# A change to a kernel

A Trainium2 kernel in raw Bass. Each change is traced through the code before it is run; then its result is given, and at the end why.

## The inputs

From the reference program:

~~~python
kernel_name = 'mk_flamingo_gated_d4_seqx_r4_8a89f1'
~~~

The reference program's inputs, by name, type and shape:

~~~text
x: float32 [8, 256, 256]
ctx_768: float32 [8, 256, 192]
mask_BxS_bk0: bool [8, 256]
g_xattn: float32 [4]
g_ffn: float32 [4]
L0_xattn_Wv: float32 [128, 256]
L0_xattn_bv: float32 [128]
L0_xattn_Wt: float32 [128, 192]
L0_xattn_bt: float32 [128]
L0_ffn_router_w: float32 [8, 256]
L0_ffn_router_b: float32 [8]
L0_ffn_w1: float32 [8, 256, 1024]
L0_ffn_b1: float32 [8, 1024]
L0_ffn_w2: float32 [8, 1024, 256]
L0_ffn_b2: float32 [8, 256]
L0_ffn_gamma: float32 [256]
L0_ffn_beta: float32 [256]
L1_xattn_Wq: float32 [256, 256]
L1_xattn_Wkv: float32 [512, 192]
L1_ffn_Wg: float32 [8, 256]
L1_ffn_W1: float32 [8, 682, 256]
L1_ffn_W2: float32 [8, 682, 256]
L1_ffn_W3: float32 [8, 256, 682]
L2_xattn_w_q: float32 [256, 1024]
L2_xattn_w_k: float32 [192, 1024]
L2_xattn_w_v: float32 [192, 1024]
L2_xattn_w_o: float32 [1024, 256]
L2_xattn_b_o: float32 [256]
L2_ffn_gate_w: float32 [8, 256]
L2_ffn_gate_bias: float32 [8]
L2_ffn_w1: float32 [8, 256, 256]
L2_ffn_w3: float32 [8, 256, 256]
L2_ffn_w2: float32 [8, 256, 256]
L2_ffn_sw1: float32 [512, 256]
L2_ffn_sw3: float32 [512, 256]
L2_ffn_sw2: float32 [256, 512]
L3_xattn_Wq: float32 [256, 256]
L3_xattn_bq: float32 [256]
L3_xattn_Wk: float32 [192, 256]
L3_xattn_bk: float32 [256]
L3_xattn_Wv: float32 [192, 256]
L3_xattn_bv: float32 [256]
L3_xattn_Wo: float32 [256, 256]
L3_xattn_bo: float32 [256]
L3_ffn_g_info: float32 [12, 2, 256]
L3_ffn_W_qkv: float32 [256, 768]
L3_ffn_W_proj: float32 [256, 256]
L3_ffn_b_proj: float32 [256]
~~~

## The kernel

This version passes the check below. Parts that the changes do not touch are left out, as marked.

~~~python
from collections import defaultdict
from contextlib import ExitStack
import concourse.bass as bass
from concourse import mybir
F32 = mybir.dt.float32
U8 = mybir.dt.uint8
I32 = mybir.dt.int32
F32R = mybir.dt.float32r
ALU = mybir.AluOpType
ACT = mybir.ActivationFunctionType
AXX = mybir.AxisListType.X
RMAX = bass.bass_isa.ReduceOp.max
P = 128
B, S, D = 8, 256, 256
T = S // P
NT = B * T
DC = D // P
CTX, CK = 192, 96
NH = 16
HV = 128
# ... lines 21 to 27 stand in the diff
F1T = -(-F1 // P)
F2 = 256
NE = 8
NREG = 5
# ... lines 32 to 38 left out
class Attn:
    def __init__(self, name, d, qscale, proj=False, bias=False, mask=False, clip=False, split=False):
        self.name, self.d, self.qscale = name, d, qscale
        self.proj, self.bias, self.mask, self.clip, self.split = proj, bias, mask, clip, split
# ... lines 43 to 47 left out
        self.ones = self.vs > d
        self.kdim, self.kt = (P, DC) if split else (CK, 2)
        self.units = NH + (1 if split else 0)
        self.qjobs = self.groups // 2
        self.vjobs = T * self.width // 512
        self.kjobs = self.qjobs + (1 if split else 0)
        self.jobs = [0, 1, 2, 5, 6] if d == 16 else [j % 7 for j in range(12)]
# ... lines 55 to 73 left out
L3F = Attn("l3f", 16, 0.25, proj=True, split=True)
class Mix:
    def __init__(self, name, f, ring, parts, slots, shared):
        self.name, self.f, self.ring, self.parts, self.slots, self.shared = name, f, ring, parts, slots, shared
        self.ft = -(-f // P)
        self.first = NBLK if shared else 0
        self.jobs = [tuple(range(shared))] * self.first + [(shared + k,) for k in range(NE + DYN)]
        self.sets = shared + NE + DYN
        self.tiles = [[(w, h) for w in job for h in range(self.ft)] for job in self.jobs]
        self.a0 = [sum(len(t) for t in self.tiles[:k]) for k in range(len(self.jobs) + 1)]
        self.job_of = [k for k, t in enumerate(self.tiles) for _ in t]
        self.base = defaultdict(int)
        self.total = {"lg": B, "gd": 1, "ga": 1, "rk": 1, "mk": 1, "sl": 1, "dy": 1, "sc": 16 * 2 * NT,
                      "wh": parts * self.sets, "ws": parts * self.sets,
                      "tp": len(self.jobs), "xh": 2 * len(self.jobs), "xl": len(self.jobs), "y": 2 * len(self.jobs),
                      "yo": 2 * len(self.jobs)}
        for n in ("a", "sil", "prod", "hid"):
            self.total[n] = self.a0[-1]
# ... lines 92 to 96 left out
        for q in range(ring):
            for part in range(parts):
                self.total[f"w{q + ring * part}"] = 16 * len(range(q, self.sets, ring))
    def loaded(self, w, part):
        q = f"w{w % self.ring + self.ring * part}"
        return q, self.base[q] + 16 * (w // self.ring + 1)
    def rows_in(self, k):
        q, n = f"xg{(k - self.first) % 2}", (k - self.first) // 2
# ... lines 105 to 121 left out
class Chain:
# ... lines 123 to 128 left out
    def leave(self, n):
        assert self.k == self.per, f"{self.sem}: {self.k} increments in the body, {self.per} said"
        self.total += n * self.per
        self.base, self.k = self.total, 0
    def link(self, ins):
        self.k += 1
        ins.then_inc(self.sem, 1)
        self.eng.wait_ge(self.sem, self.base + self.k)
def build(nc, a, out, layers=8):
    ctx = ExitStack()
    with ctx:
        def sb(name, shape, dt=F32):
            return ctx.enter_context(nc.sbuf_tensor(name, shape, dt))
# ... lines 142 to 146 left out
        bank = [ctx.enter_context(nc.psum_tensor(f"bank{k}", [P, 512], F32)) for k in range(8)]
        x = sb("x", [P, NT, D])
        ident = sb("ident", [P, P])
        ones = sb("ones", [P, P])
# ... lines 151 to 206 left out
        def weights(e, s, w, part=None):
            flat = e[:, :, :].rearrange("p u w -> p (u w)")
            o, size, up = w % s.ring * expert_size(s.f), expert_size(s.f), expert_size(s.f) - s.ft * D
            return flat[:, slice(o, o + size) if s.parts == 1 else slice(o, o + up) if part == 0 else slice(o + up, o + size)]
        def expert(s, w):
            f = s.f
            full, part = f // P * P, DC * P if f % P else 0
            n, cuts = DC * full, []
            for e in (ewh, ewl):
                o = w % s.ring * expert_size(f)
                e = e[:, :, :].rearrange("p u w -> p (u w)")[:, o:o + expert_size(f)]
                cuts.append((e[:, 0:n].rearrange("p (c f) -> p c f", c=DC),
                             e[:, n:2 * n].rearrange("p (c f) -> p c f", c=DC),
                             e[:, 2 * n:2 * n + part].rearrange("p (c f) -> p c f", c=DC) if part else None,
                             e[:, 2 * n + part:expert_size(f)].rearrange("p (c f) -> p c f", c=-(-f // P))))
            return cuts
        ARENA = 16 * S + T * NH * 64 + (3 + 8) * 512 + 8 * S
        arena = under("arena", [P, ARENA])
        split = sb("split", [P, ARENA], F32R)
        xn = sb("xn", [P, T, D])
# ... lines 227 to 230 left out
        def cut(n):
            o[0] += n
            return arena[:, o[0] - n:o[0]]
# ... lines 234 to 242 left out
        xt2 = arena[:, ARENA - DC * S:ARENA].rearrange("p (c s) -> p c s", c=DC)
        xtb = [xt, xt2]
        sq = [arena[:, k * 512:(k + 1) * 512] for k in range(2)]
        gprod = arena[:, 1024:1536]
        ssq, ssg, inv, inv2 = (arena[:, 2048 + k * NT * NH:2048 + (k + 1) * NT * NH] for k in range(4))
        hid0 = arena[:, 0:F0 // P * S].rearrange("p (c s) -> p c s", s=S)
        class Room:
            pass
        rooms = {}
# ... lines 252 to 259 stand in the diff
            if s.shared:
                halves = [arena[:, n + 2048 + k * 512:n + 2560 + k * 512] for k in range(4)]
                seconds, r.all = arena[:, n + 1024:n + 2048], arena[:, n:n + NT * D]
            else:
                halves = [arena[:, n + 1024:n + 1536]] + [w13[:, k * 512:k * 512 + 512] for k in range(3)]
                seconds, r.all = w13[:, 1536:2560], arena[:, 0:NT * D]
            r.rows = [t.rearrange("p (t d) -> p t d", d=D) for t in (arena[:, n:n + 1024], seconds)]
            r.all = r.all.rearrange("p (t d) -> p t d", d=D)
            r.y = [t.rearrange("p (t d) -> p t d", d=D) for t in halves]
            r.back = arena[:, 0:2 * NT * D].rearrange("p (t d) -> p t d", d=D)
        assert o[0] <= ARENA, (o[0], ARENA)
        scr = sb("scr", [P, NT * NE * NE])
        sil = [sb(f"sil{k}", [P, 512]) for k in range(2)]
        sc = sil + [scr[:, 512:1024]]
        evens = sb("evens", [P, 2])
        even = sb("even", [P, 2])
        tmp = scr[:, 0:D]
        z = scr[:, D:2 * D]
# ... lines 278 to 281 left out
        idle = sb("idle", [P, 3])
        pidle = sb("pidle", [P, 1])
        norms = sb("norms", [P, 2 * T])
        diag = probT[0][:, 0:T * P].rearrange("p (t q) -> p t q", t=T)
# ... lines 286 to 291 stand in the diff
        dynf = sb("dynf", [P, 2, NE])
        dyni = sb("dyni", [P, 2, NE], I32)
        ebase = sb("ebase", [P, 4, NE])
        more = sb("more", [P, 4, NE])
        lg = sb("lg", [P, NT, NE]); sel = sb("sel", [P, NT, NE]); gm = sb("gm", [P, NT])
# ... lines 297 to 305 left out
        def xnb(b, t):
            return xn[:, t, :] if b == 0 else on[t][:, :]
        names = ("x_in", "w0_in", "w0f_in", "att_in", "consts", "tanh", "phase", "out_done", "w3_in", "w2a_in", "w2b_in",
                 "xn", "xnT", "xt", "rq", "rd", "zero")
# ... lines 310 to 313 left out
        for s in (L2X, L3X, L3F):
            ph[s.name] = group(s.name, "ct", "q", "k", "v", "qc", "kc", "vc", "s", "mx", "e", "pT", "pTc", "pv",
                               "oc", "dve",
                               *(("y", "yr") if s.proj else ()),
                               *(("z",) if s.ones else ("pn", "psum")),
                               *(("on", "onT", "oT") if s.ones and s.proj else ()),
                               *(("cols", "mrow", "mrowc", "xs", "reg") if s.split else ()))
        l0x = group("l0x", "fin", "ct", "vt", "vtc", "dots", "dg", "rows", "dve")
        l0f = group("l0f", "yc", "h", "hc", "y", "dve")
        mo = group("mo", "lg", "gd", "ga", "rk", "mk", "sl", "dy", "sc", "gt0", "gt1", "gt2", "gt3",
                   "w0", "w1", "w2", "w3", "w4", "wh", "ws", "xg0", "xg1", "ys0", "ys1", "tp", "xh", "xl",
                   "a", "sil", "prod", "hid", "y", "yo", "dve")
        L2F.base.update(L1F.total)
        sm = group("sim", "q", "sq", "qc", "prod", "sums", "sqrt", "dve", "pool")
        taken = {"ct": (l0x["ct"], 16 * B), "cs": (l0x["fin"], 1 + B), "xs": (l0x["vt"], B), "ws": (l0x["vtc"], 4 * B),
                 "qs": (l0x["dots"], B), "ks": (l0x["dg"], B), "st": (l0x["rows"], B),
                 "s": (l0f["h"], B * (F0 // P)), "e": (l0f["hc"], B * (F0 // P)), "oc": (l0f["yc"], B),
                 "pv": (l0f["y"], B * T), "ones": (g["x_in"], 16), "pl0": (g["w0_in"], 16 * 6),
# ... lines 332 to 352 left out
        def entered(name, n):
            return n + (n_phase[name] - 1) * B
        @block.sync
        def _(sp):
# ... lines 357 to 369 left out
            def load_set(s, w, src):
                n = w - s.shared
# ... lines 372 to 379 left out
                for part in range(s.parts):
                    cols = slice(0, expert_size(s.f)) if s.parts == 1 else (slice(0, up), slice(up, expert_size(s.f)))[part]
                    sp.dma_start(weights(ew, s, w, part), src[:, cols]).then_inc(mo[s.loaded(w, part)[0]], 16)
            def first_experts(s, src):
                sp.wait_ge(g["phase"], n_phase[s.name] - 1 - (1 if s.shared else 0))
                for w in range(s.ring):
                    load_set(s, w, src)
            def experts(s, src):
                m, r, at = mo, rooms[s.name], s.base
                def block(k):
                    e = k - s.first
# ... lines 391 to 393 left out
                def rows_for(k):
                    e = k - s.first
                    if e == 0:
                        sp.wait_ge(m["sc"], at["sc"] + 16 * 2 * NT)
                        if s.shared:
                            sp.wait_ge(m["tp"], at["tp"] + s.first)
                    if e == NE - 2:
                        sp.wait_ge(m["dy"], at["dy"] + 1)
                    if e >= 2:
# ... lines 403 to 415 stand in the diff
                                sp.wait_ge(m["y"], at["y"] + 2 * k + 2)
                                load_set(s, w + s.ring, src)
                    if e >= 0:
                        to = block(k)
# ... lines 420 to 423 left out
            def packing(s):
                m = ph[s.name]
                sp.wait_ge(g["phase"], n_phase[s.name] - 1)
                for b in range(3):
                    for j in range(2):
                        r0 = 64 * j + s.top
                        sp.dma_start(kpack[b][r0:r0 + 2, :, :].bitcast(F32), ones[0:32, :]).then_inc(m["ones"], 16)
# ... lines 431 to 441 left out
                def rows_of(pack, hl, parts, done):
                    for j in range(2):
                        for slot, part in enumerate(parts):
                            r0 = 64 * j + 16 * slot
                            sp.dma_start(pack[r0:r0 + 16, :, :].bitcast(F32), hl[:, part, j, :].bitcast(F32))\
                                .then_inc(done, 16)
                context(0)
                for n in range(-2, B):
# ... lines 450 to 453 left out
                    if n + 2 < B:
# ... lines 455 to 457 left out
                        rows_of(kpack[(n + 2) % 3], khl, (0, 0, 1), m[f"pl{(n + 2) % 3}"])
                        sp.wait_ge(m["qs"], s.base["qs"] + 2 * n + 6)
                        rows_of(qpack[(n + 2) % 3], qhl, (0, 1, 0), m[f"pl{(n + 2) % 3}"])
# ... lines 461 to 479 left out
        def _(pool):
            nc.gpsimd.memset(ident[:, :], 0.0).then_inc(g["consts"], 1)
            nc.gpsimd.memset(ones[:, :], 1.0).then_inc(g["consts"], 1)
            nc.gpsimd.memset(tri[:, :, :], 1.0).then_inc(g["consts"], 1)
            nc.gpsimd.memset(regm[:, :], 0.0).then_inc(g["consts"], 1)
            nc.gpsimd.memset(mrow[:, :, :], 0.0).then_inc(g["consts"], 1)
            nc.gpsimd.memset(mregq[:, :], 0.0).then_inc(g["consts"], 1)
            nc.gpsimd.memset(selw[:, :], 0.0).then_inc(g["consts"], 1)
            nc.gpsimd.memset(hm[:, :, :], 0.0).then_inc(g["consts"], 1)
            nc.gpsimd.memset(bm[:, :], 0.0).then_inc(g["consts"], 1)
            nc.gpsimd.memset(rsel[:, :], 0.5).then_inc(g["consts"], 1)
            nc.gpsimd.memset(wcol[:, :], 1.0).then_inc(g["consts"], 1)
            nc.gpsimd.memset(mhalf[:, :], -0.5).then_inc(g["consts"], 1)
            nc.gpsimd.memset(even[:, :], 0.0).then_inc(g["consts"], 1)
            nc.gpsimd.memset(minus1[:, :], -1.0).then_inc(g["consts"], 1)
            pool.wait_ge(g["consts"], 14)
            for k in range(2):
                for base in (0, 64):
                    r0 = base + 32 * k
                    nc.gpsimd.memset(even[r0:r0 + 32, k:k + 1], 1.0).then_inc(g["consts"], 1)
            done = [18]
            def select(t, fill, base, pattern, cm, op=ALU.not_equal):
                pool.wait_ge(g["consts"], done[0])
                nc.gpsimd.affine_select(out=t, in_=t, compare_op=op, fill=fill, base=base,
                                        pattern=pattern, channel_multiplier=cm).then_inc(g["consts"], 1)
                done[0] += 1
# ... lines 506 to 512 left out
            pool.wait_ge(g["consts"], done[0])
            nc.gpsimd.memset(hm[:, :, :], 1.0).then_inc(g["consts"], 1)
            done[0] += 1
# ... lines 516 to 518 left out
                select(bm[:, :], 1.0, -NH * r, [[-1, NH]], 1)
            select(rsel[:, :], 0.0, 0, [[-NH, P]], 1, ALU.is_ge)
            select(rsel[:, :], 0.0, NH - 1, [[NH, P]], -1, ALU.is_ge)
            select(wcol[:, :], 0.5, -NREG, [[0, 1]], 1, ALU.is_ge)
            pool.wait_ge(g["consts"], done[0])
# ... lines 524 to 535 stand in the diff
                     (gam[:, :], a["gamma"].partition_broadcast(P)), (bet[:, :], a["beta"].partition_broadcast(P)),
                     (mask_u8[:, :], a["mask"].partition_broadcast(P))]
            loads += [(raw1[:, 0, :, :], a["wq_l1x"]), (raw1[0:CK, 1, :, :], a["wk_l1x"]),
                      (raw1[0:CK, 2, :, :], a["wv_l1x"])]
# ... lines 540 to 562 left out
            def split_packed(s):
# ... lines 564 to 568 left out
                for dst, r, w in ((wqs16, P, 0), (wks16, CK, 1), (wvs16, CK, 2)):
                    nc.gpsimd.tensor_tensor(dst[:, 1, :, :], raw1[0:r, w, :, :], dst[:, 0, :, :], ALU.subtract)\
                        .then_inc(m["ws"], 1)
            def packing(s):
                m = ph[s.name]
                pool.wait_ge(g["phase"], n_phase[s.name] - 1)
                def parts(dst, src, done, k):
                    nc.gpsimd.tensor_copy(dst[:, 0, :, :], src).then_inc(m[done], 1)
                    pool.wait_ge(m[done], s.base[done] + 2 * k + 1)
                    nc.gpsimd.tensor_tensor(dst[:, 1, :, :], src, dst[:, 0, :, :], ALU.subtract).then_inc(m[done], 1)
# ... lines 579 to 604 left out
            def mixture(s):
                m, r, at = mo, rooms[s.name], s.base
                def split_set(w):
                    for part in range(s.parts):
                        q, n = s.loaded(w, part)
                        k = w * s.parts + part
                        whole, low, high = (weights(t, s, w, part) for t in (ew, ewl, ewh))
                        pool.wait_ge(m[q], n)
                        nc.gpsimd.tensor_copy(high, whole).then_inc(m["wh"], 1)
                        pool.wait_ge(m["wh"], at["wh"] + k + 1)
                        nc.gpsimd.tensor_tensor(low, whole, high, ALU.subtract).then_inc(m["ws"], 1)
# ... lines 616 to 621 stand in the diff
                pool.wait_ge(m["sl"], at["sl"] + 1)
                for t in range(NT):
                    for w in range(2):
                        nc.gpsimd.indirect_dma_start(
# ... lines 626 to 629 left out
                if not s.shared:
                    for sem_, jobs, pairs in (("w2b_in", 14, later2[2:4]), ("w2a_in", 15, later2[0:2])):
                        pool.wait_ge(m["y"], at["y"] + 2 * jobs)
# ... lines 633 to 641 left out
                if not s.shared:
                    for dst, src in later:
                        pool.dma_start(dst, src).then_inc(g["w3_in"], 16)
            for name in run:
# ... lines 646 to 664 left out
                else:
# ... lines 666 to 670 left out
                    def normalise(n, ahead):
                        for h in range(NH):
# ... lines 673 to 677 left out
                            nc.gpsimd.tensor_tensor(p3, p3, esum[:, h, :].rearrange("p (t o) -> p t o", o=1)
                                                    .broadcast_to([P, T, S]), ALU.mult).then_inc(m["pn"], 1)
# ... lines 680 to 686 left out
        def _(dve):
# ... lines 688 to 706 left out
            def all_stats(ch, m, first=B - 1):
                for n in range(first, B):
# ... lines 709 to 715 left out
            def normalise(n, b):
                for t in range(T):
                    r = bass.ds(n * T + t, 1)
                    ts(xnb(b, t), x[:, n * T + t, :], mva[:, r, 0], rstda[:, r],
                       ALU.subtract, ALU.mult).then_inc(g["xn"], 1)
            def add_to_x(n, t, branch, scalar):
                return stt(x[:, n * T + t, :], branch, scalar, x[:, n * T + t, :], ALU.mult, ALU.add)
            def similarity():
# ... lines 724 to 734 left out
                def step(n, b, first, last):
                    if not last:
                        if not first:
                            dve.wait_ge(g["xnT"], n)
                        normalise(n + 1, 1 - b)
                    if not first:
# ... lines 741 to 772 left out
            def attention(s, gi):
# ... lines 774 to 790 left out
                def front(n):
                    dve.wait_ge(g["rd"], m["asked"] + n + 1)
                    dve.wait_ge(g["xnT"], entries(s.name, n))
                    for t in range(T):
                        ts(xn[:, t, :], x[:, n * T + t, :], mv[:, t, 0:1], rstd[:, t:t + 1],
                           ALU.subtract, ALU.mult).then_inc(g["xn"], 1)
# ... lines 797 to 895 left out
                def finish(n):
                    for t in range(T):
                        dve.wait_ge(m["y"], n * T + (t + 1 if s.ones else T))
# ... lines 899 to 933 left out
            def packing(s, gi):
# ... lines 935 to 947 left out
                def normal(n):
# ... lines 949 to 952 left out
                    for t in range(T):
                        ts(xn[:, t, :], x[:, n * T + t, :], mv[:, t, 0:1], rstd[:, t:t + 1],
                           ALU.subtract, ALU.mult).then_inc(g["xn"], 1)
# ... lines 956 to 960 left out
                def maxima(n, c):
# ... lines 962 to 968 left out
                    for t in range(T):
                        ins = tt(nmhl[:, c, t, :, 1, :], nmf[:, c, t, :, :], nmhl[:, c, t, :, 0, :], ALU.subtract)
                    ins.then_inc(m["nh"], 1)
                def queries(n):
# ... lines 973 to 976 left out
                    tt(qf[:, :, :], bank[6 + b][:, :].rearrange("p (k s) -> p k s", k=2),
                       mask_u8[:, n * S:(n + 1) * S].rearrange("p (o s) -> p o s", o=1).broadcast_to([P, 2, S]),
                       ALU.mult).then_inc(m[f"mf{b}"], 1)
                def outputs(n):
                    for t in range(T):
# ... lines 982 to 985 left out
                        ch.link(tt(tmp.rearrange("p (h e) -> p h e", h=NH), z4[:, :, 0:16],
                                   recs[:, t, :].rearrange("p (h o) -> p h o", o=1).broadcast_to([P, NH, 16]),
# ... lines 988 to 1015 left out
            def mixture(s, gi):
# ... lines 1017 to 1019 left out
                for t in range(NT):
                    ts(r.all[:, t, :], x[:, t, :], mva[:, t, 0:1], rstda[:, t:t + 1], ALU.subtract, ALU.mult)\
                        .then_inc(g["xn"], 1)
                dve.wait_ge(m["lg"], at["lg"] + B)
                full = [P, NT, NE]
                gmv = gm[:, :].rearrange("p (t o) -> p t o", o=1)
                ch.link(V.tensor_copy(lg[:, :, :], bank[0][:, 0:NT * NE].rearrange("p (t e) -> p t e", t=NT)))
                ch.link(V.tensor_reduce(gm[:, :], lg[:, :, :], AXX, ALU.max))
                ch.link(tt(sel[:, :, :], lg[:, :, :], gmv.broadcast_to(full), ALU.subtract))
                V.memset(idle[:, 0:1], 0.0).then_inc(m["gd"], 1)
                if s.shared:
# ... lines 1031 to 1033 left out
                    ch.link(tt(sel[:, :, :], sel[:, :, :], gmv.broadcast_to(full), ALU.mult))
                    ch.link(tt(lg[:, :, :], sel[:, :, :],
                               gb2[:, :].rearrange("p (o e) -> p o e", o=1).broadcast_to(full), ALU.add))
                rank = scr[:, 0:NT * NE * NE].rearrange("p (t e j) -> p t e j", e=NE, j=NE)
                four = [P, NT, NE, NE]
                of_e = lg[:, :, :].rearrange("p t (e o) -> p t e o", o=1).broadcast_to(four)
                of_j = lg[:, :, :].rearrange("p t (o j) -> p t o j", o=1).broadcast_to(four)
                lower = tri[:, :, :].rearrange("p (o e) j -> p o e j", o=1).broadcast_to(four)
# ... lines 1042 to 1045 left out
                ch.link(V.tensor_reduce(lg[:, :, :], rank, AXX, ALU.add))
                ch.link(tt(lg[:, :, :], lg[:, :, :], larger[:, :, :], ALU.add))
                ch.link(ts(larger[:, :, :], lg[:, :, :], 0.5, None, ALU.is_lt))
                ch.link(ts(lg[:, :, :], lg[:, :, :], 1.5, None, ALU.is_lt))
                V.memset(idle[:, 0:1], 0.0).then_inc(m["mk"], 1)
                ch.link(tt(second[:, :, :], lg[:, :, :], larger[:, :, :], ALU.subtract))
                both = (larger, second)
                if not s.shared:
                    dve.wait_ge(m["ga"], at["ga"] + 1)
                ch.link(tt(sel[:, :, :], sel[:, :, :], lg[:, :, :], ALU.mult))
                if not s.shared:
                    ch.link(V.tensor_reduce(gm[:, :], sel[:, :, :], AXX, ALU.add))
                    ch.link(V.reciprocal(gm[:, :], gm[:, :]))
                    ch.link(tt(sel[:, :, :], sel[:, :, :], gmv.broadcast_to(full), ALU.mult))
# ... lines 1060 to 1067 stand in the diff
                for w in range(2):
                    ins = V.tensor_reduce(slf[:, w, :], part[w], AXX, ALU.add)
                ch.link(ins)
# ... lines 1071 to 1077 stand in the diff
                square = [P, NE, NE]
                e3 = lambda t: t.rearrange("p (o e) -> p o e", o=1).broadcast_to(square)
                d3 = lambda t: t.rearrange("p (d o) -> p d o", o=1).broadcast_to(square)
                p3 = [scr[:, 512 + k * NE * NE:512 + (k + 1) * NE * NE].rearrange("p (d e) -> p d e", e=NE) for k in range(3)]
# ... lines 1082 to 1084 left out
                ch.link(tt(value, ebase[:, 1, :], start, ALU.subtract))
                ch.link(tt(p3[0], e3(end), d3(ebase[:, 2, :]), ALU.is_le))
                ch.link(tt(p3[1], e3(start), d3(ebase[:, 2, :]), ALU.is_le))
                ch.link(tt(p3[1], p3[1], p3[0], ALU.subtract))
                ch.link(tt(p3[2], e3(value), d3(ebase[:, 2, :]), ALU.add))
# ... lines 1090 to 1092 left out
                ch.link(stt(value, dynf[:, 0, :], NE - 0.5, ebase[:, 3, :], ALU.is_gt, ALU.mult))
# ... lines 1094 to 1097 left out
                for w in range(2):
                    ch.link(tt(part[w], sel[:, :, :], both[w][:, :, :], ALU.mult))
                    ch.link(V.tensor_reduce(gw[:, w, :], part[w], AXX, ALU.add))
                def low_part(k):
                    high, low = r.xt[k % 2]
                    for c in range(DC):
                        dve.wait_ge(m["xh"], at["xh"] + 2 * k + c + 1)
                        ins = tt(low[:, c, :], bank[6 + c][:, :], high[:, c, :], ALU.subtract)
                    ins.then_inc(m["xl"], 1)
# ... lines 1107 to 1118 stand in the diff
                low_part(0)
                low_part(1)
                hidden(0, 0)
                for k in range(len(s.jobs)):
                    for i in range(1, len(s.tiles[k])):
                        hidden(k, i)
                    if k + 2 < len(s.jobs):
                        low_part(k + 2)
                    if k + 1 < len(s.jobs):
                        hidden(k + 1, 0)
                    if k < s.first:
# ... lines 1130 to 1142 left out
                if not s.shared:
                    L2F.base["dve"] = at["dve"] + ch.k
                V.memset(idle[:, 0:1], 0.0).then_inc(g["phase"], 1)
            def guide():
# ... lines 1147 to 1153 left out
                ch.link(tt(q16(qg[:, :]), q16(qg[:, :]),
                           ss[:, 0:NH].rearrange("p (h o) -> p h o", o=1).broadcast_to([P, NH, 16]), ALU.mult))
                by_head = lambda t: t.rearrange("p (h e) -> p h e", e=16)
                def step(n, b, first, last):
# ... lines 1158 to 1162 left out
                    tt(gprod.rearrange("p (t d) -> p t d", t=T), bank[b][:, :].rearrange("p (t d) -> p t d", t=T),
                       qg[:, :].rearrange("p (o d) -> p o d", o=1).broadcast_to([P, T, D]), ALU.mult)                        .then_inc(sm["prod"], 1)
                    dve.wait_ge(sm["prod"], n + 1)
# ... lines 1166 to 1180 left out
                nreg = scr[:, 0:NT]
                t0 = scr[:, NT:2 * NT]
                t1 = scr[:, 2 * NT:3 * NT]
# ... lines 1184 to 1190 left out
                assert ch.base + ch.k == SIM_STEPS_BEFORE, ch.base + ch.k
# ... lines 1192 to 1205 left out
            dve.wait_ge(g["consts"], g["n_consts"])
# ... lines 1207 to 1226 left out
        def _(act):
# ... lines 1228 to 1234 left out
            def similarity():
                turned("l0x", 0)
                def step(n, b, first, last):
# ... lines 1238 to 1336 left out
            def packing(s):
# ... lines 1338 to 1344 left out
                def turned(n):
                    if n > 0:
                        act.wait_ge(m["xs"], s.base["xs"] + 2 * n)
                    ins, done = evict("xT", n, xt[:, :, :], halves)
                    ins.then_inc(done, 1)
                def keys(n):
                    if n > 0:
                        act.wait_ge(m["ks"], s.base["ks"] + 2 * n)
                    ins, done = evict("k", n, kf[:, :, :], halves)
                    ins.then_inc(done, 1)
                def values(n):
                    ins, done = evict("v", n, v16[n % 3][:, :, :].rearrange("p t (h e) -> p t h e", h=NH)[:, :, :, 0:16],
                                      lambda t: t[:, :].rearrange("p (t h e) -> p t h e", t=T, h=NH))
                    ins.then_inc(done, 1)
                def maxima(n, c):
                    if n > 0:
                        act.wait_ge(m[f"nl{c}{(n - 1) % 2}"], 32 * ((n - 1) // 2 + 1))
                    ins, done = evict(f"m{c}", n, nmT[c][:, :], lambda t: t[0:16, 0:S])
                    ins.then_inc(done, 1)
# ... lines 1364 to 1393 left out
            def mixture(s):
                m, r, at = mo, rooms[s.name], s.base
                for n in range(B):
                    if n >= 2:
                        act.wait_ge(m["lg"], at["lg"] + n - 1)
# ... lines 1399 to 1405 left out
                def silu(k, i):
                    n = s.a0[k] + i
                    rr = hidden_rows(s.f, s.tiles[k][i][1])
                    act.wait_ge(m["a"], at["a"] + n + 1)
                    if n >= 2:
                        act.wait_ge(m["prod"], at["prod"] + n - 1)
                    A(sil[n % 2][rr, :], bank[n % 2][0:rr.stop - rr.start, :], ACT.Silu).then_inc(m["sil"], 1)
# ... lines 1413 to 1431 left out
            def guide():
                turned("sim", 0)
                def step(n, b, first, last):
                    if not last:
                        turned("sim", n + 1, 1 - b)
                    act.wait_ge(sm["prod"], n + 1)
# ... lines 1438 to 1447 left out
            act.wait_ge(g["consts"], g["n_consts"])
            act.dma_start(table.rearrange("b s d -> (b s) d").rearrange("(p k) d -> p k d", p=P),
                          mrow[:, 0:1, :].broadcast_to([P, BLOCKS * 512 // P, D])).then_inc(g["zero"], 16)
# ... lines 1451 to 1463 left out
        def _(pe):
            mm, tr = nc.tensor.matmul, nc.tensor.transpose
# ... lines 1466 to 1470 left out
            def turn(name, n, b=0, first_bank=6):
                pe.wait_ge(g["xn"], entered(name, n) * T + T)
# ... lines 1473 to 1533 left out
            def attention(s):
# ... lines 1535 to 1539 left out
                def front(n):
                    pe.wait_ge(g["xn"], entered(s.name, n) * T + T)
# ... lines 1542 to 1613 left out
                def turn_probs(n, k):
                    pe.wait_ge(m["e" if s.ones else "pn"], n * U + k + 1)
# ... lines 1616 to 1672 left out
                def outputs(n):
                    if s.split:
                        pe.wait_ge(m["xs"], n * 2 + 2)
                        mm(bank[7][:, 0:D], rsel[0:NX, :], onx[0:NX, :], start=True, stop=True).then_inc(m["reg"], 1)
# ... lines 1677 to 1730 left out
            def packing(s):
# ... lines 1732 to 1737 left out
                def turned(n):
                    pe.wait_ge(g["xn"], entered(s.name, n) * T + T)
                    to, done = room("xT", n)
# ... lines 1741 to 1743 left out
                    ins.then_inc(done, 1)
                def keys(n):
                    pe.wait_ge(m["cs"], s.base["cs"] + 2 * n + 2)
                    to, done = room("k", n)
# ... lines 1748 to 1751 left out
                    ins.then_inc(done, 1)
                def values_of(n):
                    to, done = room("v", n)
# ... lines 1755 to 1758 left out
                    ins.then_inc(done, 1)
                def queries(n):
                    pe.wait_ge(m["xs"], s.base["xs"] + 2 * n + 2)
                    to, done = room("q", n)
# ... lines 1763 to 1766 left out
                    ins.then_inc(done, 1)
                def maxima(n, c):
                    pe.wait_ge(m["nh"], s.base["nh"] + 2 * n + c + 1)
                    to, done = room(f"m{c}", n)
# ... lines 1771 to 1773 left out
                    ins.then_inc(done, 1)
                def heads_of(n, h):
                    i = n * NH + h
                    ahead = 0 <= n + 1 < B
                    if ahead:
# ... lines 1779 to 1785 left out
                        for t in range(T):
                            ins = mm(bank[h % 2][:, t * S:(t + 1) * S], q[rows, r, t * P:(t + 1) * P], k[rows, r, :],
                                     start=True, stop=True)
                        ins.then_inc(m["s"], 1)
                    if 0 <= n < B:
                        if h % 8 == 0:
                            pe.wait_ge(m[f"nl{h // 8}{n % 2}"], 32 * (n // 2 + 1))
                        if n == 0 and h == 0:
                            pe.wait_ge(m["ones"], s.base["ones"] + 16 * 6)
# ... lines 1795 to 1799 left out
                        for t in range(T):
                            ins = mm(bank[2 + h % 2][:, t * S:(t + 1) * S], k[rows, r, t * P:(t + 1) * P], q[rows, r, :],
                                     start=True, stop=True)
                        ins.then_inc(m["st"], 1)
                def values(n, gr):
# ... lines 1805 to 1811 left out
                    for kt in range(T):
                        for j in range(4):
                            h = gr * 4 + j
                            ins = mm(bank[4 + gr // 2][j * 32:j * 32 + s.vs, gr % 2 * S:(gr % 2 + 1) * S],
# ... lines 1816 to 1819 left out
                def outputs(n, t):
                    pe.wait_ge(m["oc"], s.base["oc"] + 2 * n + 2)
                    to, done = room(f"z{t}", n)
                    for gr in range(4):
                        ins = tr(to[:, gr * P:(gr + 1) * P], oT16[:, gr, t * P:(t + 1) * P], ident[:, :])
                    ins.then_inc(done, 1)
# ... lines 1826 to 1848 left out
            def mixture(s, wg):
                m, r, at = mo, rooms[s.name], s.base
                name = s.name
                def logits(n):
                    pe.wait_ge(g["xt"], entries(name, n) + 1)
                    for t in range(T):
                        for c in range(DC):
                            ins = mm(bank[0][:, (n * T + t) * NE:(n * T + t + 1) * NE], xtb[n % 2][:, c, t * P:(t + 1) * P],
                                     wg[:, c, :], start=c == 0, stop=c == DC - 1)
                    ins.then_inc(m["lg"], 1)
                for n in range(B):
                    pe.wait_ge(g["xn"], entered(name, n) * T + T)
# ... lines 1861 to 1864 left out
                            ins = tr(bank[6 + n % 2][:, c * S + t * P:c * S + (t + 1) * P],
                                     r.all[:, n * T + t, c * P:(c + 1) * P], ident[:, :])
                    ins.then_inc(g["xnT"], 1)
                    if n > 0:
# ... lines 1869 to 1881 stand in the diff
                        src = r.all[:, 4 * k:4 * k + 4, :]
                    else:
                        q, n = s.rows_in(k)
                        pe.wait_ge(m[q], n)
                        src = r.rows[(k - s.first) % 2]
# ... lines 1887 to 1894 left out
                def up(k, i):
                    w, h = s.tiles[k][i]
                    n = s.a0[k] + i
                    w1, w2, ends, _ = zip(*expert(s, w))
                    if h == 0:
                        pe.wait_ge(m["ws"], at["ws"] + w * s.parts + 1)
# ... lines 1901 to 1907 stand in the diff
                            ins = mm3(bank[b + n % 2][:, :], [t[:, c, w0:w0 + P] for t in wt],
                                      [t[:, c, :] for t in r.xt[k % 2]], c == 0, c == DC - 1)
                    ins.then_inc(m["a"], 1)
                def down(k):
                    pe.wait_ge(m["ws"], at["ws"] + (s.jobs[k][-1] + 1) * s.parts)
                    pe.wait_ge(m["hid"], at["hid"] + s.a0[k + 1])
                    for i in range(2):
                        if k > 0:
                            pe.wait_ge(m["yo"], at["yo"] + 2 * k - 1 + i)
                        for j in range(2):
                            q = 2 * i + j
# ... lines 1919 to 1925 stand in the diff
                turned(1)
                up(0, 0)
                for k in range(len(s.jobs)):
                    for i in range(1, len(s.tiles[k])):
                        up(k, i)
                    if k + 2 < len(s.jobs):
                        turned(k + 2)
                    if k + 1 < len(s.jobs):
                        up(k + 1, 0)
                    down(k)
            def guide():
                turn("sim", 0)
                def step(n, b, first, last):
# ... lines 1939 to 1942 left out
                    if not first:
                        pe.wait_ge(sm["qc"], n)
                    for t in range(T):
                        for c in range(DC):
                            ins = mm(bank[b][:, t * D:(t + 1) * D], xtb[b][:, c, t * P:(t + 1) * P], wqs[:, c, :],
# ... lines 1948 to 1950 left out
            pe.wait_ge(g["consts"], g["n_consts"])
# ... lines 1952 to 1969 left out
def kernel(**inputs):
# ... lines 1971 to 1983 left out
    def per_expert(w1, w2, w3):
        f = w1.shape[0]
        full, end, half = f // P * P, f % P, P // 2
        down = np.zeros((-(-f // P) * P, D), w1.dtype)
        down[0:full] = w3.T[0:full]
        parts = [rows(w1[0:full].T, DC), rows(w2[0:full].T, DC)]
        if end:
            ends = np.zeros((P, D), w1.dtype)
            ends[0:end], ends[half:half + end] = w1[full:], w2[full:]
            down[full + half:full + half + end] = w3.T[full:]
# ... lines 1994 to 1999 left out
    shared = [(n["L2_ffn_sw1"][F2 * e:F2 * e + F2], n["L2_ffn_sw3"][F2 * e:F2 * e + F2],
               n["L2_ffn_sw2"][:, F2 * e:F2 * e + F2]) for e in range(2)]
    we2 = np.stack([per_expert(n["L2_ffn_w1"][e], n["L2_ffn_w3"][e], n["L2_ffn_w2"][e]) for e in range(NE)]
                   + [per_expert(*t) for t in shared])
# ... lines 2004 to 2036 left out
~~~

## The check

Each version is built for the chip and then run in the instruction-level simulator with its race detector on. The run must end, and the outputs must be finite and agree with the reference within bounds. A version can fail by a data race, a semaphore race, a deadlock, NaN or inf, wrong values, a read of memory that it has not written, or a refusal by the build. The simulator fills memory that was never written with NaN and refuses most reads of bytes that still belong to an earlier tile. The race detector takes semaphore waits and drains, with what follows from them, as order. Queue order serves between TensorE's matmuls and transposes, except in the row-tile case below; on another engine it does not order a compute instruction's write after an earlier compute instruction's read, whatever the distance. It also counts as data races, when nothing orders them, two engines on one PSUM bank and 32-partition quadrant, reads included; two matmuls from different row tiles of one tiling mode into one bank and quadrant; and two Pool instructions in which different Q7 cores both read or both write the same 16 partitions, the cores being counted from each operand's start partition. A wait on an engine's compute instruction covers its earlier compute instructions. Most reads of SBUF or PSUM bytes last written under another tensor's name are refused, padding included.

## Change 1, to the kernel above

~~~diff
--- before.py
+++ after.py
@@ -21,7 +21,6 @@
 F0 = 1024
 F1 = 682
 NBLK = NT * P // 512
-N_CONSTS = 69
 DYN = 7
 XROWS = 2048
 BLOCKS = 8 * XROWS // 512 + 8
@@ -252,8 +251,8 @@
         for s in (L1F, L2F):
             r = rooms[s.name] = Room()
             n = s.slots * 1024
-            r.hid = [(split[:, k * 1024:k * 1024 + 512], split[:, k * 1024 + 512:k * 1024 + 1024],
-                      arena[:, k * 1024 + 512:k * 1024 + 1024]) for k in range(s.slots)]
+            r.hid = [(split[:, k * 1024:k * 1024 + 512], split[:, k * 1024 + 512:k * 1024 + 1024])
+                     for k in range(s.slots)]
             r.xt = [[split[:, n + k * 2048 + w * 1024:n + k * 2048 + w * 1024 + 1024].rearrange("p (c s) -> p c s", c=DC)
                      for w in range(2)] for k in range(2)]
             n += 4096
@@ -286,6 +285,8 @@
         mhalf = sb("mhalf", [P, 2 * NH]); minus1 = sb("minus1", [P, T])
         strict = sb("strict", [P, P])
         second = sb("second", [P, NT, NE])
+        upto = sb("upto", [P, NE, NT])
+        within = sb("within", [P, NE, NT])
         gw = sb("gw", [P, 2, NT])
         slf = sb("slf", [P, 2, NT])
         sli = sb("sli", [P, 2, NT], I32)
@@ -403,13 +404,12 @@
                         sp.wait_ge(m["tp"], at["tp"] + k - 1)
                     sp.dma_start(r.rows[e % 2], table[block(k), :, :].rearrange("o (t p) d -> p (o t) d", p=P))\
                         .then_inc(m[f"xg{e % 2}"], 16)
-                if not s.shared:
-                    rows_for(0)
-                    rows_for(1)
+                for k in range(s.first, s.first + 2 if s.shared else 4):
+                    rows_for(k)
                 for k, job in enumerate(s.jobs):
                     e = k - s.first
-                    if s.first <= k + 2 < len(s.jobs):
-                        rows_for(k + 2)
+                    if max(s.first + 2, 4) <= k + 4 < len(s.jobs):
+                        rows_for(k + 4)
                     if e >= -1:
                         for w in job:
                             if w + s.ring < s.sets:
@@ -524,12 +524,16 @@
             nc.gpsimd.memset(strict[:, :], 1.0).then_inc(g["consts"], 1)
             done[0] += 1
             select(strict[:, :], 0.0, 0, [[1, P]], -1, ALU.is_gt)
+            pool.wait_ge(g["consts"], done[0])
+            nc.gpsimd.memset(within[:, :, :], 1.0).then_inc(g["consts"], 1)
+            pool.wait_ge(g["consts"], done[0] + 1)
+            nc.gpsimd.memset(within[:, :, 0:1], 0.0).then_inc(g["consts"], 1)
+            done[0] += 2
             for e in range(NE):
                 for row, value in enumerate((e * XROWS, e * (XROWS // 512) + 1, e, NE * XROWS // 512 + e)):
                     nc.gpsimd.memset(ebase[:, row, e:e + 1], float(value)).then_inc(g["consts"], 1)
                     done[0] += 1
             g["n_consts"] = done[0]
-            assert done[0] == N_CONSTS, done[0]
             pool.dma_start(w01, a["w01"]).then_inc(g["w0f_in"], 16)
             pool.dma_start(w02, a["w02"]).then_inc(g["w0f_in"], 16)
             loads = [(b01[:, :], a["b01"]), (b02[:, :], a["b02"].partition_broadcast(P)),
@@ -616,6 +620,7 @@
                 all_rows = table.rearrange("b s d -> (b s) d")
                 pool.wait_ge(g["phase"], n_phase[s.name] - 1)
                 root({"asked": asked[s.name]}, 1, rstda[:, :], rstda[:, :], mhalf[:, 0:NT])
+                pool.wait_ge(g["xn"], entered(s.name, B) * T)
                 for w in range(s.ring):
                     split_set(w)
                 pool.wait_ge(g["zero"], 16)
@@ -1060,8 +1065,12 @@
                 ch.link(ts(sel[:, :, :], sel[:, :, :], tgf[:, gi:gi + 1], None, ALU.mult))
                 part = [scr[:, w * NT * NE:(w + 1) * NT * NE].rearrange("p (t e) -> p t e", e=NE) for w in range(3)]
                 dve.wait_ge(m["rk"], at["rk"] + 1)
-                ch.link(tt(part[2], bank[1][:, 0:NT * NE].rearrange("p (t e) -> p t e", e=NE),
-                           ebase[:, 0:1, :].broadcast_to(full), ALU.add))
+                ch.link(V.tensor_tensor_scan(upto[:, :, :].rearrange("p e t -> p (e t)"), within[:, :, :].rearrange("p e t -> p (e t)"),
+                                             bank[1][:, 0:NT * NE], 0.0, ALU.mult, ALU.add))
+                before = scr[:, 384:384 + NT * NE].rearrange("p (e t) -> p e t", e=NE)
+                ch.link(tt(before, upto[:, :, :], bank[1][:, 0:NT * NE].rearrange("p (e t) -> p e t", e=NE), ALU.subtract))
+                ch.link(tt(before, before, bank[1][:, NT * NE:2 * NT * NE].rearrange("p (e t) -> p e t", e=NE), ALU.add))
+                ch.link(tt(part[2], before.rearrange("p e t -> p t e"), ebase[:, 0:1, :].broadcast_to(full), ALU.add))
                 for w in range(2):
                     ins = tt(part[w], part[2], both[w][:, :, :], ALU.mult)
                 ch.link(ins)
@@ -1071,7 +1080,7 @@
                 ch.link(V.tensor_copy(sli[:, :, :], slf[:, :, :]))
                 V.memset(idle[:, 0:1], 0.0).then_inc(m["sl"], 1)
                 extra, start, end, value = (more[:, k, :] for k in range(4))
-                rows_of = bank[1][:, NT * NE:NT * NE + NE]
+                rows_of = upto[:, :, NT - 1]
                 ch.link(ts(extra, rows_of, 512.0, None, ALU.is_gt))
                 ch.link(stt(extra, rows_of, 1024.0, extra, ALU.is_gt, ALU.add))
                 ch.link(stt(extra, rows_of, 1536.0, extra, ALU.is_gt, ALU.add))
@@ -1107,12 +1116,12 @@
                 def hidden(k, i):
                     n, h = s.a0[k] + i, s.tiles[k][i][1]
                     rr = hidden_rows(s.f, h)
-                    hi, lo, whole = (t[rr, :] for t in r.hid[n % s.slots])
+                    hi, lo = (t[rr, :] for t in r.hid[n % s.slots])
+                    whole = bank[(2 if rr.start == 0 else 0) + n % 2][rr, :]
                     if n >= s.slots:
                         dve.wait_ge(m["y"], at["y"] + 2 * s.job_of[n - s.slots] + 2)
                     dve.wait_ge(m["sil"], at["sil"] + n + 1)
-                    tt(whole, sil[n % 2][rr, :], bank[(2 if rr.start == 0 else 0) + n % 2][rr, :], ALU.mult)\
-                        .then_inc(m["prod"], 1)
+                    tt(whole, sil[n % 2][rr, :], whole, ALU.mult).then_inc(m["prod"], 1)
                     dve.wait_ge(m["prod"], at["prod"] + n + 1)
                     ch.link(V.tensor_copy(hi, whole))
                     tt(lo, whole, hi, ALU.subtract).then_inc(m["hid"], 1)
@@ -1869,13 +1878,10 @@
                         logits(n - 1)
                 logits(B - 1)
                 pe.wait_ge(m["mk"], at["mk"] + 1)
-                mm(bank[1][:, 0:NT * NE], strict[:, :], lg[:, :, :].rearrange("p t e -> p (t e)"), start=True, stop=False)
-                for t in range(NT - 1):
-                    n = NT - 1 - t
-                    mm(bank[1][:, (t + 1) * NE:NT * NE].rearrange("p (k e) -> p k e", e=NE), ones[:, :],
-                       lg[:, t:t + 1, :].broadcast_to([P, n, NE]), start=False, stop=t == NT - 2)
-                for t in range(NT):
-                    ins = mm(bank[1][:, NT * NE:NT * NE + NE], ones[:, :], lg[:, t, :], start=t == 0, stop=t == NT - 1)
+                chosen = lg[:, :, :].rearrange("p t e -> p e t")
+                for k, w in ((0, ones), (1, strict)):
+                    ins = mm(bank[1][:, k * NT * NE:(k + 1) * NT * NE].rearrange("p (e t) -> p e t", e=NE), w[:, :], chosen,
+                             start=True, stop=True)
                 ins.then_inc(m["rk"], 1)
                 def turned(k):
                     if k < s.first:
@@ -1901,7 +1907,7 @@
                     if i == 0:
                         pe.wait_ge(m["xl"], at["xl"] + k + 1)
                     if n >= 2:
-                        pe.wait_ge(m["prod"], at["prod"] + n - 1)
+                        pe.wait_ge(m["hid"], at["hid"] + n - 1)
                     full = hidden_rows(s.f, h).start == 0
                     for b, wt, w0 in ((0, w1, h * P), (2, w2, h * P)) if full else ((0, ends, 0),):
                         for c in range(DC):
@@ -1919,7 +1925,7 @@
                             for n, (w, h) in enumerate(s.tiles[k]):
                                 rr = hidden_rows(s.f, h)
                                 ins = mm3(bank[4 + i][:, j * D:(j + 1) * D],
-                                          [t[rr, q * P:(q + 1) * P] for t in r.hid[(s.a0[k] + n) % s.slots][0:2]],
+                                          [t[rr, q * P:(q + 1) * P] for t in r.hid[(s.a0[k] + n) % s.slots]],
                                           [cut_[3][rr, h, :] for cut_ in expert(s, w)], n == 0, n == len(s.tiles[k]) - 1)
                         ins.then_inc(m["y"], 1)
                 turned(0)
~~~

### Trace

1. The hunks in order.
- N_CONSTS and its assert go.
- `r.hid` shrinks to (hi, lo), both in `split`.
- New SBUF tensors `upto` and `within`, [128, 8, 16] fp32.
- Sync's `rows_for` is prefetched at distance 4 (slots `r.rows`, semaphores xg0/xg1, tp).
- Pool writes `within` (consts +2).
- Pool gains a wait on `xn`.
- Router: scan and two adds from bank 1, `before` at scr 384:512; `rows_of` moves to `upto`.
- `hidden` keeps its product in PSUM.
- Rank matmuls become two.
- `up` waits on `hid` instead of `prod`.
- `down` drops `[0:2]`.

2. Constants. After `select(strict…)` the count is c. Pool waits c, memsets `within` to 1, waits c+1, memsets column t=0 to 0, then `done[0] += 2`. The overlapping writes are ordered. The ebase memsets touch other bytes. `g["n_consts"]` takes the new count (71 against 69), and DVE, ACT and PE wait for it. The removed assert was the only printed use of N_CONSTS; the left-out lines cannot be checked. The two tensors add 1 KiB per partition; no total can be formed.

3. Rank matmuls. NT=16, NE=8. `chosen` is lg seen as [128, 8, 16]. k=0 with `ones` writes bank 1 columns 0:128, the tile count of each (e, t) on every partition. k=1 with `strict` writes 128:256, the count on lower partitions. Does the second `start=True` damage the first? The Trainium skill's PSUM page says that such a flag clears bits and not data, and nothing accumulates onto columns 0:128 later. Partition is dim 0 in both operands, and 128 columns fit the bank. `rk` rises once, on the last matmul, and matmuls complete in order, so DVE's wait covers both. `mk` still guards lg, which DVE only reads meanwhile.

4. Scan. State = within·state + count: at t=0 the factor is 0, so each expert restarts. upto[e,0]=c0, upto[e,1]=c0+c1, upto[e,15]=all rows of e. `before = upto - count` is the exclusive prefix, and adding columns 128:256 gives the old rank. The transposed view plus `ebase[:, 0:1, :]` yields the old part[2]. Each instruction has at most one PSUM tensor input; the scan's `within` is SBUF and its counts PSUM. Values are small integers, exact in fp32.

5. scr overlap. part[0..2] cover 0:384, `before` 384:512, p3 starts at 512. Earlier contents (`rank`) were read by a linked tensor_reduce. All the new writes are linked, so read-after-write and write-after-read are both waited. `rows_of = upto[:, :, NT - 1]` is [128, 8] with step 16, the same shape as the old PSUM slice, and is written under its own name before being read. In the second mixture the scan rewrites `upto` after the linked readers of the first; the left-out lines 1082 to 1084 and 1090 to 1092 are not judged. Three more links raise `ch.k`, which `L2F.base["dve"] = at["dve"] + ch.k` follows.

6. Bank 1 against `up(0, 1)`, which has no n≥2 wait. `up(0, 0)` waits xl ≥ at+1, incremented by `low_part(0)` on DVE, later than every router read of bank 1. A wait on a DVE instruction covers its earlier ones, so the bank is free.

7. `hidden` in PSUM. `whole` for a full tile n is bank 2+n%2; for the tail (rr starting at 64) it is bank n%2 rows 64 up. The copy waits `prod`; lo follows through the link and reads one PSUM and one SBUF input. Can PE overwrite `whole` before lo reads it? `up(n)` waits hid ≥ at+n-1: n=2 needs hid 1, tile 0's lo finished; n=7 needs hid 6, tile 5's. That is the right tile for parity n%2.

8. ACT collisions. For a tail, ACT reads bank n%2 rows 0:64, then DVE waits sil n+1 before touching rows 64 up of that bank. ACT's next read of the bank is silu(n+2), behind `a` of up(n+2), itself behind hid. silu(n+1) reads the other bank. sil[n%2] is read only by the product, so ACT's unchanged `prod` wait still suffices. Down uses banks 4 and 5, low_part 6 and 7.

9. Could the hid wait deadlock? hidden(n-2) already waited for `y` ahead of `prod`; between prod and hid stand only DVE instructions. No new edge to PE arises.

10. Pool's wait: entered(s, B)·T = (8+(n_phase-1)·8)·2 = 16·n_phase. PE waits for the same total at n=7. DVE raises it with NT=16 increments after `root`, which Pool has already issued. The splits come later, and the normalise loop does not read them. Lines 1017 to 1019 are left out.

11. Prefetch, non-shared (first 0, 15 jobs). Pre-loop: rows 0, 1, then row 2 waits tp 1 (turned(0)) and row 3 waits tp 2 (turned(1)). Both precede PE's loop. In trip k=0, row 4 waits tp 3, turned(2), which PE issues in iteration 0 before down(0). Trip 7: row 11 waits tp 10, turned(9), before down(7). Last: k=10, row 14 waits turned(12). The bound max(2,4)=4 leaves no row skipped or repeated.

12. Shared (first 4, 19 jobs). Rows 4 and 5 are pre-loop; row 4 waits for all scatters and tp 4, so r.all has been read by turned(3) before being overwritten. turned(3) needs only first-loaded sets 0 and 1, and sync's trips 0 and 1 issue nothing that PE awaits in the printed lines. k=2: row 6 waits tp 5, turned(4), which needs row 4, already issued. k=3: row 7 waits turned(5), before the load's wait y 8 for down(3). k=14: row 18 waits turned(16).

13. Is there a cycle with stores or weights? Sync at trip k waits for turned(k+2). PE needs for that the rows k+2 (issued earlier), weights of job k and down(k-1), served by earlier trips. Sync already waited for down(k), later in PE's queue. Two loads on one xg semaphore never coexist: each waits for tp of the previous user, whose PE transpose had waited the full 16. `dy` is awaited at row e=6, still ahead of dynamic rows; DVE issues the router before the jobs. The register handling in `block` is left out.

14. Weighing. No fault found. The riskiest access is the product living in PSUM until lo is computed, closed by `pe.wait_ge(m["hid"], at["hid"] + n - 1)`; next comes the four-ahead prefetch, closed by the tp wait and PE's `turned(k + 2)` ahead of `down(k)`. What remains is unseen use of N_CONSTS and the space total. The forecast is a pass.

Verdict before the run: it passes the check (chance of passing: 84 in 100).

### Result

The version passed the check. It also gave the right result on a Trainium2 chip.

## Why change 1 passed

A near version deadlocked:

~~~text
DeadlockException: Deadlock detected!
simulate(): machine quiescent with 21 timeline(s) still parked — deadlock:
  core 0 I-14406: parked on SemWait { wait: SyncWait { sync_type: semaphore, id: 215, ant_name: Some("mo_xg0"), wait_mode: sem_ge_imm, wait_value: Some(160), wait_reg: None }, receive_overhead_ns: 12 }
  core 0 I-2152: parked on SemWait { wait: SyncWait { sync_type: semaphore, id: 210, ant_name: Some("mo_w2"), wait_mode: sem_ge_imm, wait_value: Some(160), wait_reg: None }, receive_overhead_ns: 35 }
[cut]
~~~

From that version to this one:

~~~diff
--- before.py
+++ after.py
@@ -405,11 +405,9 @@
                     sp.dma_start(r.rows[e % 2], table[block(k), :, :].rearrange("o (t p) d -> p (o t) d", p=P))\
                         .then_inc(m[f"xg{e % 2}"], 16)
-                for k in range(s.first, s.first + 4 if not s.shared else s.first):
+                for k in range(s.first, s.first + 2 if s.shared else 4):
                     rows_for(k)
                 for k, job in enumerate(s.jobs):
                     e = k - s.first
-                    if s.first <= k + 2 < len(s.jobs) and e < 0:
-                        rows_for(k + 2)
-                    if e >= 0 and k + 4 < len(s.jobs):
+                    if max(s.first + 2, 4) <= k + 4 < len(s.jobs):
                         rows_for(k + 4)
                     if e >= -1:
~~~

The weakest place is the count of row loads on sync. In the shared mixture `s.first` is 4, with 4 + 8 + 7 = 19 jobs. The pre-loop now issues rows 4 and 5, and `max(s.first + 2, 4) <= k + 4` issues rows 6, 7, ... 18 at trips 2, 3, ... 14. Each row is loaded once.

The near version had no pre-loop rows there. Its `e < 0` branch gave rows 4 and 5 at trips 2 and 3. Its `e >= 0` branch began at trip 4 with row 8, so rows 6 and 7 were never loaded. The message fits. L1F's 15 jobs put 8 loads on xg0, or 128, if the base is that total; row 4 makes 144, and 160 is row 6. PE's `turned(6)` waits for it. Sync, at row 8, waits tp 7, which `turned(6)` would give. The mo_w2 wait is likely a weight set queued behind that stuck sync queue; the ring size is not printed.

The new waits close too: row k waits tp k-1, so `turned(k - 2)` has read the slot, and PE issues `turned(k + 2)` ahead of `down(k)`. The deciding rule, one load per awaited row, comes from the code; the message confirms its breach.

The trace in hindsight. The forecast was right. Steps 11 and 12 decided it, by showing each row issued once and each tp wait met in time.

Step 1: "scan and two adds from bank 1" is wrong. After the scan, bank 1 feeds one subtract and one add; the second add takes `ebase`.

Step 13: "Sync already waited for down(k)" is wrong. At trip k `rows_for(k + 4)` comes first, and the wait for y 2k+2 follows it; only down(k-1) and earlier can have been awaited. The conclusion stands.

Steps 2, 5, 10 and 13 left unprinted lines open; step 7's tail rows rest on the unprinted `hidden_rows`. The pass settles the space total and any unseen use of N_CONSTS.

To carry over. When a prefetch distance changes in a loop whose first jobs take no load, list the row issued at every trip for each variant of the loop, and check that every awaited row appears exactly once.
